# A change to a kernel

A Trainium2 kernel in Tile for eight cores. Each change is traced through the code before it is run; then its result is given, and at the end why.

## The reference

~~~python
import numpy as np
import jax
import jax.numpy as jnp
def _softmax(x, axis=-1):
    return jax.nn.softmax(x, axis=axis)
def _gelu(x):
    return jax.nn.gelu(x, approximate=True)
def _silu(x):
    return jax.nn.silu(x)
def _sigmoid(x):
    return jax.nn.sigmoid(x)
def _layernorm(x, axis=-1, eps=1e-05):
    m = jnp.mean(x, axis=axis, keepdims=True)
    v = jnp.var(x, axis=axis, keepdims=True)
    return (x - m) / jnp.sqrt(v + eps)
def _scatter_add(tgt, idx, src, axis=0):
    return tgt.at[idx].add(src)
def _segment_sum(src, seg, n):
    return jax.ops.segment_sum(src, seg, n)
kernel_name = 'mk_vit_tower_d1_tok_img1024_r4_a5115e'
def setup_float32(seed: int=0):
    np.random.seed(seed)
    _w = jnp.asarray
    def _rec_inputs():
        import jax
        import jax.numpy as jnp
        _rk = jax.random.key(0)
        x = -0.00016672 + 0.999947 * jax.random.normal(jax.random.fold_in(_rk, 1), (64, 3, 96, 96), jnp.float32)
        return x
    x = _rec_inputs()
    def _L0_tok_setup():
        import jax, jax.numpy as jnp
        import numpy as np
        IMG = 96
        P = 16
        C = 3
        D = 256
        B = 64
        key = jax.random.key(0)
        kx, kw, kb = jax.random.split(key, 3)
        fan_in = C * P * P
        bound = 1.0 / np.sqrt(fan_in)
        x = jax.random.normal(kx, (B, C, IMG, IMG), dtype=jnp.float32)
        W = jax.random.uniform(kw, (D, fan_in), dtype=jnp.float32, minval=-bound, maxval=bound)
        b = jax.random.uniform(kb, (D,), dtype=jnp.float32, minval=-bound, maxval=bound)
        return {'x': x, 'W': W, 'b': b}
    _L0_tok_all = _L0_tok_setup()
    _L0_tok_in = {k: v for k, v in _L0_tok_all.items() if k in ('W', 'b')}
    del _L0_tok_all
    def _L0_attn_setup():
        import jax, jax.numpy as jnp
        import numpy as np
        LN_EPS = 1e-05
        NUM_HEAD = 16
        key = jax.random.key(0)
        ks = jax.random.split(key, 10)
        B, S, E = (2, 512, 256)
        sc = 0.02
        return {'x': jax.random.normal(ks[0], (B, S, E), jnp.float32), 'wq': jax.random.normal(ks[1], (E, E), jnp.float32) * sc, 'bq': jax.random.normal(ks[2], (E,), jnp.float32) * sc, 'wk': jax.random.normal(ks[3], (E, E), jnp.float32) * sc, 'bk': jax.random.normal(ks[4], (E,), jnp.float32) * sc, 'wv': jax.random.normal(ks[5], (E, E), jnp.float32) * sc, 'bv': jax.random.normal(ks[6], (E,), jnp.float32) * sc, 'wo': jax.random.normal(ks[7], (E, E), jnp.float32) * sc, 'bo': jax.random.normal(ks[8], (E,), jnp.float32) * sc, 'gamma': jnp.ones((E,), jnp.float32), 'beta': jnp.zeros((E,), jnp.float32)}
    _L0_attn_all = _L0_attn_setup()
    _L0_attn_in = {k: v for k, v in _L0_attn_all.items() if k in ('wq', 'bq', 'wk', 'bk', 'wv', 'bv', 'wo', 'bo', 'gamma', 'beta')}
    del _L0_attn_all
    def _L0_ffn_setup():
        import jax, jax.numpy as jnp
        import numpy as np
        NUM_EXPERTS = 8
        EXPERT_CAPACITY = 2.0
        key = jax.random.key(0)
        k1, k2, k3, k4 = jax.random.split(key, 4)
        B, T, C, H, E = (4, 1024, 256, 1024, NUM_EXPERTS)
        x = jax.random.normal(k1, (B, T, C), jnp.float32)
        gate_w = jax.random.normal(k2, (C, E), jnp.float32) * 0.02
        w1 = jax.random.normal(k3, (E, C, H), jnp.float32) * 0.02
        w2 = jax.random.normal(k4, (E, H, C), jnp.float32) * 0.02
        return {'x': x, 'gate_w': gate_w, 'w1': w1, 'w2': w2}
    _L0_ffn_all = _L0_ffn_setup()
    _L0_ffn_in = {k: v for k, v in _L0_ffn_all.items() if k in ('gate_w', 'w1', 'w2')}
    del _L0_ffn_all
    return {'x': x, 'L0_tok_W': _L0_tok_in['W'], 'L0_tok_b': _L0_tok_in['b'], 'L0_attn_wq': _L0_attn_in['wq'], 'L0_attn_bq': _L0_attn_in['bq'], 'L0_attn_wk': _L0_attn_in['wk'], 'L0_attn_bk': _L0_attn_in['bk'], 'L0_attn_wv': _L0_attn_in['wv'], 'L0_attn_bv': _L0_attn_in['bv'], 'L0_attn_wo': _L0_attn_in['wo'], 'L0_attn_bo': _L0_attn_in['bo'], 'L0_attn_gamma': _L0_attn_in['gamma'], 'L0_attn_beta': _L0_attn_in['beta'], 'L0_ffn_gate_w': _L0_ffn_in['gate_w'], 'L0_ffn_w1': _L0_ffn_in['w1'], 'L0_ffn_w2': _L0_ffn_in['w2']}
def reference_float32(x, L0_tok_W, L0_tok_b, L0_attn_wq, L0_attn_bq, L0_attn_wk, L0_attn_bk, L0_attn_wv, L0_attn_bv, L0_attn_wo, L0_attn_bo, L0_attn_gamma, L0_attn_beta, L0_ffn_gate_w, L0_ffn_w1, L0_ffn_w2):
    import jax
    import jax.numpy as jnp
    def _L0_tok_ref(x, W, b):
        import jax, jax.numpy as jnp
        import numpy as np
        IMG = 96
        P = 16
        C = 3
        D = 256
        B = 64
        Bsz, Cc, H, Wd = x.shape
        gh, gw = (H // P, Wd // P)
        patches = x.reshape(Bsz, Cc, gh, P, gw, P).transpose(0, 2, 4, 1, 3, 5)
        patches = patches.reshape(Bsz, gh * gw, Cc * P * P)
        return jnp.einsum('bnf,df->bnd', patches, W) + b
    def _L0_attn_ref(x, wq, bq, wk, bk, wv, bv, wo, bo, gamma, beta):
        import jax, jax.numpy as jnp
        import numpy as np
        LN_EPS = 1e-05
        NUM_HEAD = 16
        B, S, E = x.shape
        H = NUM_HEAD
        D = E // H
        Q = x @ wq + bq
        K = x @ wk + bk
        V = x @ wv + bv
        Q = Q.reshape(B * H, S, D)
        K = K.reshape(B * H, S, D)
        V = V.reshape(B * H, S, D)
        scores = jnp.einsum('bqd,bkd->bqk', Q, K) / jnp.sqrt(jnp.float32(D))
        attn = jax.nn.softmax(scores, axis=-1)
        ctx = jnp.einsum('bqk,bkd->bqd', attn, V)
        ctx = ctx.reshape(B, S, E)
        out = ctx @ wo + bo
        out = out + x
        mu = jnp.mean(out, axis=-1, keepdims=True)
        var = jnp.var(out, axis=-1, keepdims=True)
        out = (out - mu) * jax.lax.rsqrt(var + LN_EPS) * gamma + beta
        return out
    def _L0_ffn_ref(x, gate_w, w1, w2):
        import jax, jax.numpy as jnp
        import numpy as np
        NUM_EXPERTS = 8
        EXPERT_CAPACITY = 2.0
        B, T, C = x.shape
        E = gate_w.shape[1]
        cap = int(EXPERT_CAPACITY * T / E)
        scores = jnp.einsum('BTC,CE->BTE', x, gate_w)
        probs = jax.nn.softmax(scores, axis=-1)
        probs_et = jnp.transpose(probs, (0, 2, 1))
        top_p, top_idx = jax.lax.top_k(probs_et, cap)
        xin = jnp.take_along_axis(x[:, None, :, :], top_idx[..., None], axis=2)
        h = jax.nn.gelu(jnp.einsum('BElC,ECH->BElH', xin, w1), approximate=False)
        y = jnp.einsum('BElH,EHC->BElC', h, w2)
        y = y * top_p[..., None]
        b_idx = jnp.arange(B)[:, None, None]
        out = jnp.zeros((B, T, C), x.dtype).at[b_idx, top_idx].add(y)
        return out
    h = _L0_tok_ref(x, L0_tok_W, L0_tok_b)
    h = h + _L0_attn_ref(_layernorm(h, axis=-1), L0_attn_wq, L0_attn_bq, L0_attn_wk, L0_attn_bk, L0_attn_wv, L0_attn_bv, L0_attn_wo, L0_attn_bo, L0_attn_gamma, L0_attn_beta)
    h = h + _L0_ffn_ref(_layernorm(h, axis=-1), L0_ffn_gate_w, L0_ffn_w1, L0_ffn_w2)
    return h
_drawn_inputs = setup_float32
def setup_float32(seed=0):
    import zlib
    import numpy as np
    out = dict(_drawn_inputs(seed))
    spreads = {'L0_attn_gamma': (1.0, 0.2), 'L0_attn_beta': (0.0, 0.1)}
    factors = {'L0_attn_wq': 8.0,
     'L0_attn_bq': 8.0,
     'L0_attn_wk': 8.0,
     'L0_attn_bk': 8.0,
     'L0_attn_wv': 5.237,
     'L0_attn_bv': 8.0,
     'L0_attn_wo': 5.009,
     'L0_attn_bo': 4.436,
     'L0_ffn_gate_w': 3.791,
     'L0_ffn_w1': 3.341,
     'L0_ffn_w2': 3.267}
    for name, (base, spread) in spreads.items():
        noise = np.random.default_rng([zlib.crc32(name.encode()), seed]).standard_normal(out[name].shape)
        drawn = base * np.exp(spread * noise) if base else spread * noise
        out[name] = jnp.asarray(drawn.astype(out[name].dtype))
    for name, factor in factors.items():
        out[name] = (out[name] * factor).astype(out[name].dtype)
    return out
def setup_inputs():
    return {k: jnp.asarray(v).astype(jnp.bfloat16) for k, v in setup_float32(0).items()}
def reference(**inputs):
    out = reference_float32(**{k: v.astype(jnp.float32) for k, v in inputs.items()})
    return jax.tree.map(lambda v: v.astype(jnp.bfloat16), out)
~~~

## The kernel

This version passes the check below. Parts that the changes do not touch are left out, as marked.

~~~python
import numpy as np
import ml_dtypes
import concourse.bass as bass
import concourse.tile as tile
from concourse import mybir
from concourse.libnrt import ArmIdentity
from concourse.replica_groups import get_dma_mask_from_physical
ACT = mybir.ActivationFunctionType
ALU = mybir.AluOpType
AX = mybir.AxisListType
BF = mybir.dt.bfloat16
F16 = mybir.dt.float16
# ... lines 13 to 15 left out
def _consts():
# ... lines 17 to 23 left out
    for b in range(2):
        nsel[64 * b:64 * b + 36, 64 * b:64 * b + 64] = -1.0
        kmask[64 * b + 36:64 * b + 64] = -1e30
        dmask[64 * b:64 * b + 36] = np.repeat(np.eye(36), 8, axis=1)
# ... lines 28 to 44 left out
def kernel(tc, ins, outs):
    nc = tc.nc
    out = outs[0]
    x = ins["x"]
    eye, nsel_n, kmask_n, pmask_n, dmask_n, esel_n, iota_n, dm_n, om_n, off_n, rsum_n = _consts()
    bfn, hn = ml_dtypes.bfloat16, np.float16
    V, A, G, T = nc.vector, nc.scalar, nc.gpsimd, nc.tensor
    with (
        tc.tile_pool(name="sb", bufs=1) as sb,
        tc.tile_pool(name="wk", bufs=4) as wk,
    ):
        pool = []
        def newpool(name):
            if pool:
                endpool()
            cm = tc.tile_pool(name=name, bufs=1, space=bass.MemoryType.PSUM)
            pool.append(cm)
            pool.append(cm.__enter__())
            pool.reverse()
        def endpool():
            pool.pop().__exit__(None, None, None)
            pool.pop()
        def pO(shape, dt=F32, name="po"):
            return pool[0].tile(shape, dt, name=name, tag="O", bufs=7)
        def pP(shape, dt=F32, name="pp"):
            return pool[0].tile(shape, dt, name=name, tag="P", bufs=4)
        def pA(shape, dt=F32, name="pa"):
            return pool[0].tile(shape, dt, name=name, tag="A", bufs=3)
        def pB(shape, dt=F32, name="pb"):
            return pool[0].tile(shape, dt, name=name, tag="B", bufs=2)
        def const(arr, dt, name):
            t = sb.tile(list(arr.shape), dt, name=name)
            d = nc.inline_tensor(np.ascontiguousarray(arr), name="c_" + name)
            return t, d
        newpool("ps1")
        def load(arr, dt, name, eng):
            t, d = const(arr, dt, name)
            eng.dma_start(out=t[:], in_=d[:])
            return t
        A.add_instruction(mybir.InstLoadActFuncSet(name=nc.get_next_instruction_name(), act_func_set_id=6, ins=[], outs=[]))
        xp = sb.tile([96, 3, 768], BF, name="xp")
        Wsb = sb.tile([128, 2, 768], BF, name="Wsb")
        Wv = ins["L0_tok_W"].rearrange("(k p) f -> p k f", p=128)
        xv = [x[:, c].rearrange("b (g y) w -> b g (y w)", y=8) for c in range(3)]
        nc.sync.dma_start(out=xp[:, 0], in_=xv[0])
        nc.scalar.dma_start(out=xp[:, 1], in_=xv[1])
        idb = load(eye.astype(bfn), BF, "idb", nc.sync)
        nc.scalar.dma_start(out=xp[:, 2], in_=xv[2])
        nc.sync.dma_start(out=Wsb[:, :, 0:384], in_=Wv[:, :, 0:384])
        nc.scalar.dma_start(out=Wsb[:, :, 384:768], in_=Wv[:, :, 384:768])
        btok = sb.tile([1, 256], BF, name="btok")
        nc.sync.dma_start(out=btok[:], in_=ins["L0_tok_b"][:].unsqueeze(0))
        brow = sb.tile([36, 4, 32], BF, name="brow")
# ... lines 98 to 103 stand in the diff
        nc.sync.dma_start(out=wkr[:], in_=ins["L0_attn_wk"].rearrange("(k p) n -> p k n", p=128))
# ... lines 105 to 123 stand in the diff
        off = load(off_n, F32, "off", nc.sync)
# ... lines 125 to 138 stand in the diff
        onef = sb.tile([1, 32], F32, name="onef")
        V.memset(onef[:], 1.0)
        eps = sb.tile([72, 1], F32, name="eps")
        V.memset(eps[:], 1e-5)
        QC = sb.tile([128, 1184], F16, name="QC")
        KC = sb.tile([128, 1184], F16, name="KC")
        V.memset(QC[:, 1152:1184], 0.0)
        V.memset(KC[:, 1152:1184], 0.0)
        V2 = sb.tile([128, 16, 4, 2, 16], F16, name="V2")
        ones2 = sb.tile([128, 32], F16, name="ones2")
        V.memset(ones2[:], 1.0)
        mx = [sb.tile([128, 4, 8], BF, name=f"mx{i}") for i in range(2)]
        R = [sb.tile([128, 4, 36, 8], BF, name=f"R{i}") for i in range(2)]
        m9 = sb.tile([64, 16], F32, name="m9")
        G.memset(m9[:], -5.0)
        idh = sb.tile([128, 128], F16, name="idh")
        G.tensor_copy(out=idh[:], in_=idb[:])
        wq = sb.tile([128, 2, 16, 32], BF, name="wq")
        G.memset(wq[:, :, :, 16:32], 0.0)
        wkv = sb.tile([128, 2, 16, 32], BF, name="wkv")
        for k in range(2):
            G.tensor_copy(out=wkv[:, k, :, 0:16], in_=wkr[:, k].rearrange("p (j d) -> p j d", d=16))
            G.tensor_copy(out=wkv[:, k, :, 16:32], in_=wvr[:, k].rearrange("p (j d) -> p j d", d=16))
            G.tensor_copy(out=wq[:, k, :, 0:16], in_=wqr[:, k].rearrange("p (j d) -> p j d", d=16))
        Sel = sb.tile([72, 4, 8, 32], F16, name="Sel")
        SelA = sb.tile([72, 3, 8, 64], F16, name="SelA")
        SelB = sb.tile([72, 8, 32], F16, name="SelB")
        hT = [sb.tile([128, 8 * 72 + 16], BF, name=f"hT{e}") for e in range(8)]
        wps = pool[0].tile([128, 512], F32, name="wps", tag="W", bufs=1)
        def warm(n, t=wps, w=512, l=wm):
# ... lines 169 to 174 stand in the diff
        def xtr(c):
            V.tensor_copy(out=xr[:, c].rearrange("q g (y w) -> q y g w", w=16), in_=xp[:, c].rearrange("q (y g w) -> q y g w", g=6, w=16))
            t = pO([128, 6, 96], BF, name="xtp")
            for g in range(6):
                T.transpose(out=t[:, g, :], in_=xr[:, c, g, :], identity=idb[0:96, 0:96])
            (V.tensor_copy if c == 2 else A.copy)(xT[:, c * 2:c * 2 + 2, :].rearrange("p y (b g) -> p g b y", g=6), t[:].rearrange("p g (b y) -> p g b y", y=2))
        def wtr(half):
            t = pO([128, 3, 256], BF, name="wtp")
            for f in range(3):
                for k in range(2):
# ... lines 185 to 190 stand in the diff
        wtr(0)
        wtr(1)
        xn = sb.tile([72, 4, 256], F16, name="xn")
        xnb = sb.tile([72, 4, 256], F16, name="xnb")
        hs = sb.tile([72, 4, 256], F32, name="hs")
        hb = sb.tile([72, 4, 256], F32, name="hb")
        def stats(src, name):
            st = wk.tile([72, 6], F32, name="st", tag="st")
            V.bn_stats(out=st[:], in_=src)
            mv = wk.tile([72, 2], F32, name="mv", tag="mv")
            V.bn_aggr(out=mv[:], in_=st[:])
            lv = wk.tile([72, 1], F32, name="lv", tag="lv")
            A.activation(lv[:], mv[:, 1:2], ACT.Ln, bias=eps[:])
            rs = wk.tile([72, 1], F32, name="rs", tag="rs")
            A.activation(rs[:], lv[:], ACT.Exp, scale=-0.5)
            return mv, rs
        xnT = sb.tile([128, 2, 288], F16, name="xnT")
        hps = []
        def embed(p):
            hp = pO([72, 256], name="hp")
            o = hp[:]
            T.matmul(o, lhsT=ones[:], rhs=btok[:], start=True, stop=False)
            for f in range(6):
                T.matmul(o, lhsT=xT[:, f, p * 72:p * 72 + 72], rhs=WT[:, f, :], start=False, stop=(f == 5))
# ... lines 215 to 221 stand in the diff
            if p % 2 == 0:
                xtt[0] = pO([128, 2, 2, 72], F16, name="xntp")
            t = xtt[0][:, p % 2]
            for k in range(2):
                T.transpose(out=t[:, k], in_=xn[:, p, k * 128:(k + 1) * 128], identity=idh[0:72, 0:72])
            (V.tensor_copy if p < 2 else A.copy)(xnT[:, :, p * 72:p * 72 + 72], t)
        embed(0)
# ... lines 229 to 234 stand in the diff
        for e in range(8):
            G.memset(hT[e][:, 576:592], 0.0)
        bcol = sb.tile([128, 2, 4], F32, name="bcol")
        bt = pO([128, 36], BF, name="bt")
        T.transpose(out=bt[:], in_=brow[:].rearrange("g j r -> g (j r)"), identity=idb[0:36, 0:36])
        V.tensor_copy(out=bcol[:, 0], in_=bt[:, 0:4])
        V.tensor_copy(out=bcol[:, 1], in_=bt[:, 32:36])
# ... lines 242 to 247 stand in the diff
                t = pO([128, 288], name="qk1")
                for k in range(2):
                    T.matmul(t[:], lhsT=w[:, k, 4 * g:4 * g + 4, :].rearrange("f j r -> f (j r)"), rhs=xnT[:, k, :],
                             start=(k == 0), stop=(k == 1))
                if s == 0:
                    V.tensor_scalar(out=QK1[s][:, g, :], in0=t[:], scalar1=bcol[:, s, g:g + 1], scalar2=None, op0=ALU.add)
                else:
                    A.activation(QK1[s][:, g, :], t[:], ACT.Identity, bias=bcol[:, s, g:g + 1])
        for jj in range(4):
            for s, dst in ((0, QC), (1, KC)):
                t = pO([128, 4, 72], name="qk2")
                for p in range(4):
                    T.matmul(t[32 * p:32 * p + 32], lhsT=idh[:, 32 * jj:32 * jj + 32], rhs=QK1[s][:, :, p * 72:p * 72 + 72],
                             start=True, stop=True)
                (V.tensor_copy if s == 0 else A.copy)(
                    dst[:, 0:1152].rearrange("r (t g j) -> r j g t", g=4, j=4)[:, jj], t[:])
        newpool("ps2")
        ctxT = sb.tile([128, 576], F16, name="ctxT")
        PTs = [sb.tile([128, 2, 8, 36], F16, name=f"PT{i}") for i in range(4)]
        tS, tT = {}, {}
        def spots(i):
            for hh in range(8):
                for ab in range(2):
                    for p in range(4):
                        yield hh, ab, p, i * 576 + (hh * 2 + ab) * 36
        def two(name):
            return [pP([128, 2, 512], name=name) for _ in range(2)]
        def doS(i):
            S = tS[i] = two("S")
            for hh, ab, p, c0 in spots(i):
                T.matmul(S[p // 2][64 * ab:64 * ab + 64, p % 2, hh * 36:hh * 36 + 36],
                         lhsT=QC[32 * p:32 * p + 16, c0:c0 + 64], rhs=KC[32 * p:32 * p + 16, c0:c0 + 36], start=True, stop=True)
        def doMax(i):
            S = tS[i]
            for g in range(2):
                V.tensor_reduce(out=mx[i][:, 2 * g:2 * g + 2, :], in_=S[g][:, :, 0:288].rearrange("q p (h k) -> q p h k", k=36),
                                op=ALU.max, axis=AX.X)
        def doR(i):
            for g in range(2):
                V.tensor_tensor(out=R[i][:, 2 * g:2 * g + 2], in0=mx[i][:, 2 * g:2 * g + 2, :].unsqueeze(2).to_broadcast([128, 2, 36, 8]),
                                in1=dmask[:].rearrange("p (q h) -> p q h", h=8).unsqueeze(1).to_broadcast([128, 2, 36, 8]), op=ALU.mult)
        def doST(i):
            ST = tT[i] = tT[i] if i in tT else two("ST")
            for hh, ab, p, c0 in spots(i):
                T.matmul(ST[p // 2][64 * ab:64 * ab + 64, p % 2, hh * 36:hh * 36 + 36],
                         lhsT=KC[32 * p:32 * p + 16, c0:c0 + 64], rhs=QC[32 * p:32 * p + 16, c0:c0 + 36],
                         start=(hh == 0), stop=False, skip_group_check=True)
        def doN(i):
            ST = tT[i]
            for p in range(4):
                T.matmul(ST[p // 2][:, p % 2, 0:288], lhsT=nsel[:], rhs=R[i][:, p].rearrange("q k h -> q h k"),
                         start=False, stop=True, skip_group_check=True)
            for g in range(2):
                A.activation(PTs[2 * i + g][:].rearrange("k p h q -> k p (h q)"), ST[g][:, :, 0:288], ACT.Exp, scale=0.25, bias=kmask[:])
        def doAV(i):
            N, D = two("C")
            for ab in range(2):
                for p in range(4):
                    T.matmul(D[32 * p:32 * p + 32, ab, 0:288], lhsT=ones2[64 * ab:64 * ab + 36, :],
                             rhs=PTs[2 * i + p // 2][64 * ab:64 * ab + 36, p % 2].rearrange("k h q -> k (h q)"), start=True, stop=True)
            for hh in range(8):
                for ab in range(2):
                    for p in range(4):
                        T.matmul(N[32 * p:32 * p + 32, ab, hh * 36:hh * 36 + 36],
                                 lhsT=V2[64 * ab:64 * ab + 36, i * 8 + hh, p].rearrange("k b d -> k (b d)"),
                                 rhs=PTs[2 * i + p // 2][64 * ab:64 * ab + 36, p % 2, hh, :], start=True, stop=True)
            rc = wk.tile([128, 2, 288], F32, name="rc", tag="rc", bufs=2)
            A.activation(rc[:], D[:, :, 0:288], ACT.Ln)
            tp = []
            for par in range(2):
                rp = wk.tile([128, 2, 144], F32, name="rp", tag="rp", bufs=4)
                A.activation(rp[:], rc[:, :, par:288:2], ACT.Exp, scale=-1.0, bias=pmask[:, par:par + 1])
                t = wk.tile([128, 2, 144], F16, name="tp", tag="tp", bufs=4)
                V.tensor_tensor(out=t[:], in0=N[:, :, par:288:2], in1=rp[:], op=ALU.mult)
                tp.append(t)
            V.tensor_tensor(out=ctxT[:, i * 288:i * 288 + 288].rearrange("r (h b c) -> r b h c", h=8, b=2),
                            in0=tp[0][:].rearrange("r b (h c) -> r b h c", h=8), in1=tp[1][:].rearrange("r b (h c) -> r b h c", h=8), op=ALU.add)
        def doV(banks, n0):
            for n, (bk, cnt) in enumerate(banks):
                for m in range(cnt):
                    h8 = n0 + 3 * n + m
                    for ab in range(2):
                        c0 = (h8 * 2 + ab) * 36
                        T.matmul(bk[64 * ab:64 * ab + 64, m * 64:m * 64 + 64], lhsT=KC[:, c0:c0 + 64], rhs=esel[:], start=True, stop=True)
                h0 = n0 + 3 * n
                A.copy(V2[:, h0:h0 + cnt], bk[:, 0:64 * cnt].rearrange("k (h p d) -> k h p d", h=cnt, p=4)
                       .unsqueeze(3).to_broadcast([128, cnt, 4, 2, 16]))
        def spare(tiles):
            return [t[:, b, 288:480] for t in tiles for b in range(2)]
        doS(0)
        doMax(0)
        tT[0] = two("ST")
        doV([(b, 3) for b in spare(tT[0])], 0)
        doST(0)
        doR(0)
        doS(1)
        doN(0)
        doMax(1)
        doR(1)
        sp1 = spare(tS[1])
        doV([(sp1[0], 3), (sp1[1], 1)], 12)
        doST(1)
# ... lines 350 to 448 stand in the diff
        V.max(out=m8[:], in_=pt)
        wr = sb.tile([64, 72], F32, name="wr")
        V.match_replace(out=wr[:], in_to_replace=m8[:], in_values=pt, imm_value=-2.0)
        V.max(out=m9[:, 8:16], in_=wr[:])
        wr2 = sb.tile([64, 72], F32, name="wr2")
        V.match_replace(out=wr2[:], in_to_replace=m9[:, 1:9], in_values=wr[:], imm_value=-2.0)
        selm = sb.tile([64, 72], F32, name="selm")
        V.tensor_scalar(out=selm[:], in0=wr2[:], scalar1=-1.5, scalar2=None, op0=ALU.is_lt)
        cum = sb.tile([64, 72], F32, name="cum")
        V.tensor_tensor_scan(out=cum[:], data0=selm[:], data1=selm[:], initial=off[:], op0=ALU.add, op1=ALU.max)
        code = sb.tile([64, 72], F16, name="code")
        V.tensor_tensor(out=code[:], in0=cum[:], in1=selm[:], op=ALU.mult)
        G.tensor_copy(out=wz[1][0:64, 0:8], in_=code[:, 0:8])
        cd = pB([72, 4, 8], name="cd")
        T.matmul(cd[:].rearrange("t p e -> t (p e)"), lhsT=code[:], rhs=rsum[:], start=True, stop=True)
        warm(2, wt[:, 1], 256, wz[1])
        xin = [[sb.tile([128, 4, 72], F16, name=f"xin{q}{ch}") for ch in range(2)] for q in range(2)]
        for q in range(2):
            for hf in range(2):
                V.tensor_tensor(out=Sel[:, hf * 2:hf * 2 + 2, q * 4:q * 4 + 4, 0:18],
                                in0=cd[:, hf * 2:hf * 2 + 2, q * 4:q * 4 + 4].unsqueeze(3).to_broadcast([72, 2, 4, 18]),
                                in1=iota[:].unsqueeze(1).unsqueeze(1).to_broadcast([72, 2, 4, 18]), op=ALU.is_equal)
            ts = [pA([128, 2, 512], name="xinp")[:, 0], pB([128, 512], name="xinp")]
            for ch in range(2):
                for p in range(4):
                    T.matmul(ts[ch][:, p * 72:p * 72 + 72], lhsT=x2[:, p, ch * 128:(ch + 1) * 128],
                             rhs=Sel[:, p, q * 4:q * 4 + 4, 0:18], start=True, stop=True)
            for ch in range(2):
                (V.tensor_copy if ch == 1 else A.copy)(
                    xin[q][ch][:].rearrange("c e (p s) -> c p e s", s=18),
                    ts[ch][:, 0:288].rearrange("c (p e s) -> c p e s", p=4, s=18))
            for p in range(4):
                dst = SelA[:, p, q * 4:q * 4 + 4, 18 * p:18 * p + 18] if p < 3 else SelB[:, q * 4:q * 4 + 4, 0:18]
                G.tensor_tensor(out=dst, in0=Sel[:, p, q * 4:q * 4 + 4, 0:18],
                                in1=pr[:, p, q * 4:q * 4 + 4].unsqueeze(2).to_broadcast([72, 4, 18]), op=ALU.mult)
        ysA = [sb.tile([128, 256], BF, name=f"ysA{m}") for m in range(4)]
        ysB = [sb.tile([128, 128], BF, name=f"ysB{i}") for i in range(4)]
        mineA = [sb.tile([108, 256], BF, name=f"mineA{g}") for g in range(2)]
        mineB = sb.tile([72, 256], BF, name="mineB")
        everyA = sb.tile([108, 7, 2, 256], BF, name="everyA")
        everyB = sb.tile([72, 7, 256], BF, name="everyB")
        def ffn1(e):
            t = pA([128, 2, 512], name="l1")
            for k8 in range(8):
                for k in range(2):
                    T.matmul(t[:, k8 // 4, (k8 % 4) * 72:(k8 % 4) * 72 + 72], lhsT=w1[:, e, k, k8 * 128:(k8 + 1) * 128],
                             rhs=xin[e // 4][k][:, e % 4, :], start=(k == 0), stop=(k == 1))
            A.activation(hT[e][:, 0:576].rearrange("p (b c) -> p b c", b=2), t[:, :, 0:288], ACT.Gelu)
        def ffn2A(m):
            y = pB([128, 256], name="y")
            for k8 in range(8):
                for e2 in range(2):
                    e = 2 * m + e2
                    T.matmul(y[64 * e2:64 * e2 + 64, :], lhsT=hT[e][:, k8 * 72:k8 * 72 + 64],
                             rhs=w2[:, e, k8, :], start=(k8 == 0), stop=(k8 == 7), skip_group_check=True)
            V.tensor_copy(out=ysA[m][:], in_=y[:])
        yB = []
        def ffn2B(q, ks):
# ... lines 507 to 509 left out
            for k8 in ks:
                for e4 in range(4):
                    e = q * 4 + e4
                    T.matmul(y[32 * e4:32 * e4 + 32, :], lhsT=hT[e][:, k8 * 72 + 54:k8 * 72 + 86],
                             rhs=w2[:, e, k8, :], start=(k8 == 0), stop=(k8 == 7), skip_group_check=True)
# ... lines 515 to 517 left out
        SWT = sb.tile([128, 14, 72], F16, name="SWT")
        def swt():
            swp = pB([128, 14, 72], F16, name="swp")
            for m in range(4):
                for p in range(3):
                    T.transpose(out=swp[:, 3 * m + p, :], in_=SelA[:, p, 2 * m:2 * m + 2, :].rearrange("t e s -> t (e s)"), identity=idh[0:72, 0:72])
            for q in range(2):
                T.transpose(out=swp[:, 12 + q, :], in_=SelB[:, q * 4:q * 4 + 4, :].rearrange("t e s -> t (e s)"), identity=idh[0:72, 0:72])
            V.tensor_copy(out=SWT[:], in_=swp[:])
        fo = []
        def combA(ms):
            for m in ms:
                for g in range(2):
                    if m == 0:
                        fo.append(pA([108, 2, 512], name="fo")[:, 0, 0:256])
                    T.matmul(fo[g], lhsT=SWT[:, 3 * m:3 * m + 3, :].rearrange("s p t -> s (p t)")[:, 108 * g:108 * g + 108], rhs=ysA[m][:],
                             start=(m == 0), stop=(m == 3), skip_group_check=True)
            if ms[-1] == 3:
                for g in range(2):
                    V.tensor_tensor(out=mineA[g][:], in0=fo[g], in1=h2a[:, g], op=ALU.add)
        def combB(q):
            for i in range(2):
                T.matmul(foB[:, i, 0:128], lhsT=SWT[:, 12 + q, :], rhs=ysB[2 * q + i][:], start=(q == 0), stop=(q == 1), skip_group_check=True)
# ... lines 541 to 548 left out
        swt()
        ffn2A(2)
        combA([0, 1])
        ffn2A(3)
        combA([2])
        ffn2B(0, range(4))
        combA([3])
        ffn2B(0, range(4, 8))
        ffn2B(1, range(8))
        foB = pA([72, 2, 512], name="foB")
        combB(0)
        combB(1)
        V.tensor_tensor(out=mineB[:].rearrange("t (i c) -> t i c", i=2), in0=foB[:, :, 0:128], in1=h2[:, 3].rearrange("t (i c) -> t i c", i=2), op=ALU.add)
        endpool()
        ov = out.rearrange("(r b) t c -> r (b t) c", r=8)
        parts = [(everyA[:, :, g], mineA[g][:], ov[:, 108 * g:108 * g + 108, :].rearrange("r q c -> q r c")) for g in range(2)]
        parts.append((everyB[:], mineB[:], ov[:, 216:288, :].rearrange("r q c -> q r c")))
        peers = {int(a.logical): a.pa for a in (ArmIdentity(k, n=128) for k in range(128))}
        with tc.collective(replica_groups=[list(range(8))], shared_outs=[everyA[:], everyB[:]], sems=3) as cc:
            for arm in tc.SwitchCoreId([mybir.EngineType.Pool, mybir.EngineType.SP], n=128):
                rank = arm.logical % 8
                if rank == 0:
                    cc.wait_entry_barrier(synchronizes=[everyA[:], everyB[:]])
                    inc = sum(bin(get_dma_mask_from_physical(peers[arm.logical + r].phys, arm.pa.phys)).count("1") for r in range(1, 8))
                    for sem, (ev, mn, o) in zip(cc.sems, parts):
                        cc.wait_inc(sem, inc, acquire=[ev])
                        nc.sync.dma_start(out=o[:, 0], in_=mn)
                        nc.sync.dma_start(out=o[:, 1:8], in_=ev)
                else:
                    to = peers[arm.logical - rank]
# ... lines 579 to 581 stand in the diff
~~~

## The check

Each version is built for the chip and then run in the instruction-level simulator with its race detector on. The run must end, and the outputs must be finite and agree with the reference within bounds. A version can fail by a data race, a semaphore race, a deadlock, NaN or inf, wrong values, a read of memory that it has not written, or a refusal by the build. The simulator fills memory that was never written with NaN and refuses most reads of bytes that still belong to an earlier tile. Tile gives a tile its slot at its first write; tiles of one tag take their slots in the order in which the code first writes them, while other ready work may be reordered; a deadlock over slots is found when the kernel is built.

## Change 1, to the kernel above

~~~diff
--- before.py
+++ after.py
@@ -98,6 +98,10 @@
         V.memset(brow[:], 0.0)
         for s, o16, nm in ((0, 0, "bq"), (1, 0, "bk"), (1, 16, "bv")):
             nc.sync.dma_start(out=brow[32 * s:32 * s + 4, :, o16:o16 + 16], in_=ins["L0_attn_" + nm].rearrange("(g j d) -> g j d", g=4, j=4))
+        won = sb.tile([128, 2, 256], BF, name="won")
+        nc.sync.dma_start(out=won[:], in_=ins["L0_attn_wo"].rearrange("(k p) n -> p k n", p=128))
+        gw = sb.tile([128, 2, 8], BF, name="gw")
+        nc.sync.dma_start(out=gw[:], in_=ins["L0_ffn_gate_w"].rearrange("(k p) n -> p k n", p=128))
         wqr = sb.tile([128, 2, 256], BF, name="wqr")
         wkr = sb.tile([128, 2, 256], BF, name="wkr")
         wvr = sb.tile([128, 2, 256], BF, name="wvr")
@@ -105,19 +109,14 @@
         nc.sync.dma_start(out=wvr[:], in_=ins["L0_attn_wv"].rearrange("(k p) n -> p k n", p=128))
         nc.sync.dma_start(out=wqr[:], in_=ins["L0_attn_wq"].rearrange("(k p) n -> p k n", p=128))
         rep = {}
-        for nm in ("bo", "gamma", "beta"):
-            rep[nm] = sb.tile([72, 256], BF, name="rep_" + nm)
-            nc.sync.dma_start(out=rep[nm][:], in_=ins["L0_attn_" + nm][:].partition_broadcast(72))
+        for nm, n, src in (("bo", 72, "L0_attn_bo"), ("gamma", 128, "L0_attn_gamma"), ("beta", 72, "L0_attn_beta"), ("btok", 72, "L0_tok_b")):
+            rep[nm] = sb.tile([n, 256], BF, name="rep_" + nm)
+            nc.sync.dma_start(out=rep[nm][:], in_=ins[src][:].partition_broadcast(n))
         esel = load(esel_n.astype(hn), F16, "esel", nc.sync)
         nsel = load(nsel_n.astype(bfn), BF, "nsel", nc.sync)
         pmask = load(pmask_n, F32, "pmask", nc.sync)
         kmask = load(kmask_n, F32, "kmask", nc.sync)
         dmask = load(dmask_n.astype(bfn), BF, "dmask", nc.sync)
-        wor = sb.tile([128, 8, 256], BF, name="wor")
-        for p in range(4):
-            nc.sync.dma_start(out=wor[32 * p:32 * p + 32], in_=ins["L0_attn_wo"].rearrange("(j r) n -> r j n", r=32))
-        gw = sb.tile([128, 2, 8], BF, name="gw")
-        nc.sync.dma_start(out=gw[:], in_=ins["L0_ffn_gate_w"].rearrange("(k p) n -> p k n", p=128))
         dm = load(dm_n, F32, "dm", nc.sync)
         om = load(om_n, F32, "om", nc.sync)
         iota = load(iota_n.astype(np.float32), F32, "iota", nc.sync)
@@ -125,14 +124,30 @@
         rsum = load(rsum_n.astype(hn), F16, "rsum", nc.sync)
         w1 = sb.tile([128, 8, 2, 1024], BF, name="w1")
         w2 = sb.tile([128, 8, 8, 256], BF, name="w2")
-        for e in range(8):
+        W2 = sb.tile([128, 2, 521], F16, name="W2")
+        wor = sb.tile([128, 8, 521], F16, name="wor")
+        wdr = tc.tile_pool(name="dr", bufs=1, space=bass.MemoryType.DRAM)
+        wdram = wdr.__enter__().tile([256, 521], F16, name="wdram")
+        def load1(e):
             nc.sync.dma_start(out=w1[:, e], in_=ins["L0_ffn_w1"][e].rearrange("(k p) h -> p k h", p=128))
-        for e in range(8):
-            nc.sync.dma_start(out=w2[:, e], in_=ins["L0_ffn_w2"][e].rearrange("(k p) c -> p k c", p=128))
+        load1(0)
+        load1(1)
+        def load2():
+            nc.sync.dma_start(out=wdram[:].rearrange("(k p) n -> p k n", p=128), in_=W2[:])
+            for p in range(4):
+                nc.sync.dma_start(out=wor[32 * p:32 * p + 32], in_=wdram[:].rearrange("(j r) n -> r j n", r=32))
+            for e in range(2, 8):
+                load1(e)
+            for e in range(8):
+                nc.sync.dma_start(out=w2[:, e], in_=ins["L0_ffn_w2"][e].rearrange("(k p) c -> p k c", p=128))
         wm = sb.tile([128, 512], BF, name="wm")
         V.memset(wm[:], 0.0)
-        wz = [sb.tile([128, 128], BF, name=f"wz{i}") for i in range(2)]
-        for i in range(2):
+        o256 = sb.tile([128, 128], BF, name="o256")
+        G.memset(o256[:], 1.0 / 256)
+        gwx = sb.tile([128, 2, 9], F16, name="gwx")
+        G.memset(gwx[:], 1.0 / 256)
+        wz = [sb.tile([128, 128], BF, name=f"wz{i}") for i in range(3)]
+        for i in range(3):
             G.memset(wz[i][:], 0.0)
         ones = sb.tile([1, 72], BF, name="ones")
         V.memset(ones[:], 1.0)
@@ -169,6 +184,60 @@
             for _ in range(n):
                 T.matmul(t[:, 0:w], lhsT=l[:, 0:128], rhs=wm[:, 0:w], start=True, stop=True)
         warm(4)
+        jk = [sb.tile([128, 256], BF, name=f"jk{i}") for i in range(2)]
+        wmean = sb.tile([128, 2], F32, name="wmean")
+        bmean = sb.tile([72, 1], F32, name="bmean")
+        boc = sb.tile([72, 256], F16, name="boc")
+        bb = sb.tile([72, 256], F16, name="bb")
+        def wprep():
+            for k in range(2):
+                A.activation(jk[0][:], won[:, k], ACT.Identity, scale=1.0 / 256, accum_out=wmean[:, k:k + 1])
+            A.activation(jk[0][0:72], rep["bo"][:], ACT.Identity, scale=1.0 / 256, accum_out=bmean[:])
+            G.tensor_tensor(out=boc[:], in0=rep["bo"][:], in1=bmean[:].to_broadcast([72, 256]), op=ALU.subtract)
+            G.tensor_tensor(out=W2[:, :, 0:256], in0=won[:], in1=wmean[:].unsqueeze(2).to_broadcast([128, 2, 256]), op=ALU.subtract)
+            G.tensor_tensor(out=W2[:, :, 256:512], in0=W2[:, :, 0:256], in1=rep["gamma"][:].unsqueeze(1).to_broadcast([128, 2, 256]), op=ALU.mult)
+            G.tensor_tensor(out=bb[:], in0=rep["beta"][:], in1=rep["btok"][:], op=ALU.add)
+        gxg = sb.tile([128, 2, 9], F16, name="gxg")
+        S1 = sb.tile([72, 4, 9], F32, name="S1")
+        cT = sb.tile([128, 2, 2, 72], F16, name="cT")
+        def gprep():
+            gm = pO([128, 8], name="gm")
+            for k in range(2):
+                T.matmul(gm[:], lhsT=o256[:], rhs=gw[:, k, :], start=(k == 0), stop=(k == 1))
+            V.tensor_tensor(out=gwx[:, :, 0:8], in0=gw[:], in1=gm[:].unsqueeze(1).to_broadcast([128, 2, 8]), op=ALU.subtract)
+            wg = pO([128, 6, 9], name="wgp")
+            for f in range(6):
+                for k in range(2):
+                    T.matmul(wg[:, f, :], lhsT=Wsb[:, k, f * 128:(f + 1) * 128], rhs=gwx[:, k, :], start=(k == 0), stop=(k == 1))
+            wgs = sb.tile([128, 6, 9], F16, name="wgs")
+            V.tensor_copy(out=wgs[:], in_=wg[:])
+            gt = pO([128, 2, 72], BF, name="gtp")
+            for k in range(2):
+                T.transpose(out=gt[:, k], in_=rep["gamma"][0:72, k * 128:(k + 1) * 128], identity=idb[0:72, 0:72])
+            V.tensor_tensor(out=gxg[:], in0=gwx[:], in1=gt[:, :, 0:1].to_broadcast([128, 2, 9]), op=ALU.mult)
+            ct = pO([128, 2, 2, 72], F16, name="ctp")
+            for i, v in enumerate((boc, bb)):
+                for k in range(2):
+                    T.transpose(out=ct[:, i, k], in_=v[:, k * 128:(k + 1) * 128], identity=idh[0:72, 0:72])
+            A.copy(cT[:], ct[:])
+            s1 = pO([72, 4, 9], name="s1p")
+            for p in range(4):
+                for k in range(2):
+                    T.matmul(s1[:, p, :], lhsT=cT[:, 1, k, :], rhs=gwx[:, k, :], start=(k == 0), stop=False)
+                for f in range(6):
+                    T.matmul(s1[:, p, :], lhsT=xT[:, f, p * 72:p * 72 + 72], rhs=wgs[:, f, :], start=False, stop=(f == 5))
+            V.tensor_copy(out=S1[:], in_=s1[:])
+            wt_ = pO([128, 2, 256], F16, name="wotp")
+            for k in range(2):
+                for n in range(2):
+                    T.transpose(out=wt_[:, n, k * 128:(k + 1) * 128], in_=W2[:, k, 256 + n * 128:256 + (n + 1) * 128], identity=idh[:])
+            wts = sb.tile([128, 2, 256], F16, name="wts")
+            A.copy(wts[:], wt_[:])
+            wog = pO([128, 2, 9], name="wogp")
+            for k in range(2):
+                for n in range(2):
+                    T.matmul(wog[:, k, :], lhsT=wts[:, n, k * 128:(k + 1) * 128], rhs=gwx[:, n, :], start=(n == 0), stop=(n == 1))
+            V.tensor_copy(out=W2[:, :, 512:521], in_=wog[:])
         xT = sb.tile([128, 6, 288], BF, name="xT")
         xr = sb.tile([96, 3, 6, 128], BF, name="xr")
         WT = sb.tile([128, 6, 256], BF, name="WT")
@@ -185,6 +254,7 @@
                     T.transpose(out=t[:, f, k * 128:(k + 1) * 128],
                                 in_=Wsb[:, k, (half * 3 + f) * 128:(half * 3 + f + 1) * 128], identity=idb[:])
             (V.tensor_copy if half == 0 else A.copy)(WT[:, half * 3:half * 3 + 3, :], t[:])
+        wprep()
         xtr(0)
         xtr(1)
         xtr(2)
@@ -215,7 +285,7 @@
             mv, rs = stats(o, "1")
             V.tensor_scalar(out=xn[:, p], in0=o, scalar1=mv[:, 0:1], scalar2=rs[:], op0=ALU.subtract, op1=ALU.mult)
             A.copy(hs[:, p], o)
-            G.tensor_tensor(out=xnb[:, p], in0=xn[:, p], in1=rep["bo"][:], op=ALU.add)
+            G.tensor_tensor(out=xnb[:, p], in0=xn[:, p], in1=boc[:], op=ALU.add)
             G.tensor_tensor(out=hb[:, p], in0=hs[:, p], in1=rep["beta"][:], op=ALU.add)
         xtt = {}
         def xntr(p):
@@ -229,6 +299,9 @@
         embed(1)
         embed(2)
         embed(3)
+        xng = sb.tile([72, 4, 256], F16, name="xng")
+        for p in range(4):
+            G.tensor_tensor(out=xng[:, p], in0=xnb[:, p], in1=rep["gamma"][0:72], op=ALU.mult)
         G.memset(Sel[:], 0.0)
         G.memset(SelA[:], 0.0)
         G.memset(SelB[:], 0.0)
@@ -242,6 +315,8 @@
         for p in range(4):
             xntr(p)
             warm(2 if p < 3 else 0)
+        gprep()
+        load2()
         QK1 = [sb.tile([128, 4, 288], F16, name=f"QK1_{s}") for s in range(2)]
         for g in range(4):
             for s, w in ((0, wq), (1, wkv)):
@@ -350,99 +425,93 @@
         doN(1)
         doAV(0)
         doAV(1)
-        opt = [pP([72, 2, 512], name="ops") for _ in range(2)]
-        ops = [opt[p // 2][:, p % 2, 0:256] for p in range(4)]
+        opt = [pP([128, 2, 512], name="ops") for _ in range(2)]
+        ops = [opt[p // 2][0:72, p % 2, 0:256] for p in range(4)]
         for p in range(4):
             T.matmul(ops[p], lhsT=idh[0:72, 0:72], rhs=xnb[:, p], start=True, stop=False, skip_group_check=True)
+        G.tensor_copy(out=wz[2][:, 0:8], in_=PTs[3][:, 0, 0, 0:8])
+        warm(9, opt[0][:, 0, 256:512], 256, wz[2])
         h2 = sb.tile([72, 4, 256], F32, name="h2")
         x2 = sb.tile([72, 4, 256], F16, name="x2")
-        x2T = sb.tile([128, 2, 288], F16, name="x2T")
         ctv = ctxT[:].rearrange("r (t j) -> r j t", j=8)
         for j in range(8):
             for p in range(4):
-                T.matmul(ops[p], lhsT=ctv[32 * p:32 * p + 32, j, :], rhs=wor[32 * p:32 * p + 32, j, :],
+                T.matmul(ops[p], lhsT=ctv[32 * p:32 * p + 32, j, :], rhs=wor[32 * p:32 * p + 32, j, 0:256],
                          start=False, stop=(j == 7), skip_group_check=True)
-        def col(nm):
-            return sb.tile([72, 4], F32, name=nm)
-        def bstats(src, mv):
+        ogt = [pP([72, 2, 512], name="ogs") for _ in range(2)]
+        ogs = [ogt[p // 2][:, p % 2] for p in range(4)]
+        for p in range(4):
+            T.matmul(ogs[p][:, 0:256], lhsT=idh[0:72, 0:72], rhs=xng[:, p], start=True, stop=False, skip_group_check=True)
+            for k in range(2):
+                T.matmul(ogs[p][:, 256:265], lhsT=xnT[:, k, p * 72:p * 72 + 72], rhs=gxg[:, k, :], start=(k == 0), stop=False, skip_group_check=True)
+            for k in range(2):
+                T.matmul(ogs[p][:, 256:265], lhsT=cT[:, 0, k, :], rhs=gxg[:, k, :], start=False, stop=False, skip_group_check=True)
+        for j in range(8):
+            for p in range(4):
+                T.matmul(ogs[p][:, 0:265], lhsT=ctv[32 * p:32 * p + 32, j, :], rhs=wor[32 * p:32 * p + 32, j, 256:521],
+                         start=False, stop=(j == 7), skip_group_check=True)
+        mv = sb.tile([72, 2, 2], F32, name="mvA")
+        va = sb.tile([72, 2], F32, name="va")
+        lA = [sb.tile([72, 2], F32, name=f"lA{g}") for g in range(2)]
+        rA = [sb.tile([72, 2], F32, name=f"rA{g}") for g in range(2)]
+        for p in (0, 1):
             st = wk.tile([72, 6], F32, name="st", tag="st")
-            V.bn_stats(out=st[:], in_=src)
-            V.bn_aggr(out=mv, in_=st[:])
-        def rsq(mv, rs, lv, p0, n):
-            A.activation(lv[:, p0:p0 + n], mv[:, p0:p0 + n, 1], ACT.Ln, bias=eps[:])
-            A.activation(rs[:, p0:p0 + n], lv[:, p0:p0 + n], ACT.Exp, scale=-0.5)
-        mvA = sb.tile([72, 4, 2], F32, name="mvA")
-        mvB = sb.tile([72, 4, 2], F32, name="mvB")
-        lvA, rsA, lvB, rsB, nmA, nmB = (col(n) for n in ("lvA", "rsA", "lvB", "rsB", "nmA", "nmB"))
-        t1 = sb.tile([72, 4, 256], F32, name="t1")
-        def nmr(nm, mv, rs, p):
-            V.scalar_tensor_tensor(out=nm[:, p:p + 1], in0=mv[:, p, 0:1], scalar=-1.0, in1=rs[:, p:p + 1], op0=ALU.mult, op1=ALU.mult)
-        def lnT(p):
-            V.scalar_tensor_tensor(out=t1[:, p], in0=ops[p], scalar=mvA[:, p, 0:1], in1=rep["gamma"][:], op0=ALU.subtract, op1=ALU.mult)
-        def lnH(p):
-            V.scalar_tensor_tensor(out=h2[:, p], in0=t1[:, p], scalar=rsA[:, p:p + 1], in1=hb[:, p], op0=ALU.mult, op1=ALU.add)
-            bstats(h2[:, p], mvB[:, p])
-        ngm = col("ngm")
-        gs = col("gs")
+            V.bn_stats(out=st[:], in_=ops[p])
+            V.bn_aggr(out=mv[:, p], in_=st[:])
+        for p in (2, 3):
+            A.activation(jk[0][0:72], ops[p], ACT.Square, scale=1.0 / 16, accum_out=va[:, p - 2:p - 1])
+        for g, src in ((0, mv[:, :, 1]), (1, va[:])):
+            A.activation(lA[g][:], src, ACT.Ln, bias=eps[:])
+            A.activation(rA[g][:], lA[g][:], ACT.Exp, scale=-0.5)
+        sx = sb.tile([72, 4, 9], F32, name="sx")
+        nm = [sb.tile([72, 1], F32, name=f"nm{p}") for p in range(4)]
+        vb = sb.tile([72, 4], F32, name="vb")
+        for p in range(4):
+            rs = rA[p // 2][:, p % 2:p % 2 + 1]
+            V.scalar_tensor_tensor(out=sx[:, p], in0=ogs[p][:, 256:265], scalar=rs, in1=S1[:, p], op0=ALU.mult, op1=ALU.add)
+            V.tensor_scalar(out=nm[p][:], in0=sx[:, p, 8:9], scalar1=-1.0, scalar2=None, op0=ALU.mult)
+            V.scalar_tensor_tensor(out=h2[:, p], in0=ogs[p][:, 0:256], scalar=rs, in1=hb[:, p], op0=ALU.mult, op1=ALU.add)
+            A.activation(jk[1][0:72], h2[:, p], ACT.Square, bias=nm[p][:], accum_out=vb[:, p:p + 1])
+        smx = sb.tile([72, 4], F32, name="smx")
+        V.tensor_reduce(out=smx[:], in_=sx[:, :, 0:8], op=ALU.max, axis=AX.X)
+        lx = sb.tile([72, 4, 8], F32, name="lx")
+        V.tensor_tensor(out=lx[:], in0=sx[:, :, 0:8], in1=smx[:].unsqueeze(2).to_broadcast([72, 4, 8]), op=ALU.subtract)
+        lB = sb.tile([72, 4], F32, name="lB")
+        rB = sb.tile([72, 4], F32, name="rB")
+        A.activation(lB[:], vb[:], ACT.Ln, scale=1.0 / 256, bias=eps[:])
+        A.activation(rB[:], lB[:], ACT.Exp, scale=-0.5)
+        lz = sb.tile([72, 4, 8], F32, name="lz")
+        V.tensor_tensor(out=lz[:], in0=lx[:], in1=rB[:].unsqueeze(2).to_broadcast([72, 4, 8]), op=ALU.mult)
         ge = sb.tile([72, 4, 8], F32, name="ge")
-        def lnX(p, act):
-            if act:
-                nmr(nmB, mvB, rsB, p)
-                A.activation(x2[:, p], h2[:, p], ACT.Identity, scale=rsB[:, p:p + 1], bias=nmB[:, p:p + 1])
-            else:
-                V.tensor_scalar(out=x2[:, p], in0=h2[:, p], scalar1=mvB[:, p, 0:1], scalar2=rsB[:, p:p + 1], op0=ALU.subtract, op1=ALU.mult)
-        def lnG(p):
-            xpt = pP([128, 2, 72], F16, name="x2tp")
-            sct = pP([72, 8], F32, name="sc")
-            for k in range(2):
-                T.transpose(out=xpt[:, k], in_=x2[:, p, k * 128:(k + 1) * 128], identity=idh[0:72, 0:72])
-            V.tensor_copy(out=x2T[:, :, p * 72:p * 72 + 72], in_=xpt[:])
-            for k in range(2):
-                T.matmul(sct[:], lhsT=x2T[:, k, p * 72:p * 72 + 72], rhs=gw[:, k, :], start=(k == 0), stop=(k == 1))
-            V.tensor_reduce(out=ngm[:, p:p + 1], in_=sct[:], op=ALU.max, axis=AX.X, negate=True)
-            A.activation(ge[:, p], sct[:], ACT.Exp, bias=ngm[:, p:p + 1], accum_out=gs[:, p:p + 1])
+        A.activation(ge[:], lz[:], ACT.Exp)
+        gs = sb.tile([72, 4], F32, name="gs")
+        V.tensor_reduce(out=gs[:], in_=ge[:], op=ALU.add, axis=AX.X)
+        nb = sb.tile([72, 4], F32, name="nb")
         for p in range(4):
-            bstats(ops[p], mvA[:, p])
-        rsq(mvA, rsA, lvA, 0, 4)
-        for p in (2, 3, 1):
-            lnT(p)
-        nmr(nmA, mvA, rsA, 0)
-        A.activation(t1[:, 0], ops[0], ACT.Identity, scale=rsA[:, 0:1], bias=nmA[:, 0:1])
-        G.tensor_tensor(out=t1[:, 0], in0=t1[:, 0], in1=rep["gamma"][:], op=ALU.mult)
-        G.tensor_tensor(out=h2[:, 0], in0=t1[:, 0], in1=hb[:, 0], op=ALU.add)
-        lnH(2)
-        lnH(3)
-        rsq(mvB, rsB, lvB, 2, 2)
-        lnH(1)
-        lnX(2, False)
-        lnX(3, False)
-        bstats(h2[:, 0], mvB[:, 0])
-        rsq(mvB, rsB, lvB, 0, 2)
-        lnG(2)
-        lnG(3)
-        lnX(1, False)
-        lnX(0, True)
-        lnG(1)
-        lnG(0)
+            G.tensor_tensor(out=nb[:, p:p + 1], in0=nm[p][:], in1=rB[:, p:p + 1], op=ALU.mult)
         h2a = sb.tile([108, 2, 256], F32, name="h2a")
-        nc.sync.dma_start(out=h2a[36:108, 1], in_=h2[:, 2])
         nc.sync.dma_start(out=h2a[0:72, 0], in_=h2[:, 0])
         nc.sync.dma_start(out=h2a[72:108, 0], in_=h2[0:36, 1])
         nc.sync.dma_start(out=h2a[0:36, 1], in_=h2[36:72, 1])
+        nc.sync.dma_start(out=h2a[36:108, 1], in_=h2[:, 2])
         newpool("ps3")
         ptt = pA([128, 2, 512], name="pt")
         pt = ptt[0:64, 0, 0:72]
         for i in range(2):
             T.matmul(pt[32 * i:32 * i + 32], lhsT=onef[:], rhs=om[:, i * 72:i * 72 + 72], start=True, stop=False, skip_group_check=True)
         wt = pA([128, 2, 512], name="wt")
+        x2t = [x2[:, p] for p in range(4)]
+        for p in range(3):
+            A.activation(x2t[p], h2[:, p], ACT.Identity, scale=rB[:, p:p + 1], bias=nb[:, p:p + 1])
         dmy = sb.tile([72, 1], F32, name="dmy")
-        A.activation(dmy[:], ge[:, 0, 0:1], ACT.Gelu)
+        A.activation(dmy[:], x2[:, 2, 0:1], ACT.Gelu)
         V.reciprocal(out=gs[:], in_=gs[:])
         pr = sb.tile([72, 4, 8], F32, name="pr")
         V.tensor_tensor(out=pr[:], in0=ge[:], in1=gs[:].unsqueeze(2).to_broadcast([72, 4, 8]), op=ALU.mult)
         for i in range(2):
             T.matmul(pt[32 * i:32 * i + 32], lhsT=pr[:].rearrange("t p e -> t (p e)"), rhs=dm[:, i * 72:i * 72 + 72],
                      start=False, stop=True, skip_group_check=True)
+        V.tensor_scalar(out=x2t[3], in0=h2[:, 3], scalar1=nm[3][:], scalar2=rB[:, 3:4], op0=ALU.add, op1=ALU.mult)
         G.tensor_copy(out=wz[0][0:72, 0:32], in_=pr[:].rearrange("t p e -> t (p e)"))
         warm(10, wt[:, 0], 256, wz[0])
         m8 = sb.tile([64, 8], F32, name="m8")
@@ -579,3 +648,4 @@
                     for sem, (ev, mn, o) in zip(cc.sems, parts):
                         cc.remote_dma(ev[:, rank - 1], mn, remote_sem=sem, pid=to.pnc, routing_id=to.rid,
                                       dma_engine_mask=get_dma_mask_from_physical(arm.pa.phys, to.phys))
+        wdr.__exit__(None, None, None)
~~~

### Trace

1. Hunks in order.
- Loads: adds `won`; `gw` moves earlier; `rep["gamma"]` grows to 128 rows; `rep["btok"]` is new; the direct bf16 `wor` load goes.
- `W2` [128,2,521] F16, `wor` [128,8,521] F16 and the DRAM tile `wdram` are new; `load2` stores W2 to DRAM, reads it back four times, then loads the rest of w1 and w2.
- `o256`, `gwx` and a third `wz` are added.
- `wprep` and `gprep` are defined, with seven pO tiles (tag O) in gprep.
- Calls: `wprep()` before `xtr(0)`; `gprep()` and `load2()` after `xntr`. `xnb` now adds `boc`; `xng` is new.
- The layernorm/gating tail is rewritten: `opt` becomes 128 partitions, `warm(9, opt[0][:, 0, 256:512], ...)` is added, and two tag-P tiles `ogs` hold 265 columns per bank.
- x2 moves after `newpool("ps3")`; `wdr.__exit__` comes at the end.

2. W2 and its round trip. `wprep` writes W2 columns 0:256 and 256:512 on GpSimd; `gprep` writes 512:521 on Vector. `load2()` follows both in the code, so all 521 columns are written before `out=wdram..., in_=W2[:]`. The view `(j r) n -> r j n` with r=32 gives j=8, matching `wor[32*p:32*p+32]` of [32,8,521]. One queue does not order a DMA's read after an earlier DMA's write, but `wdram` is a pool tile, so the read-after-write gets a semaphore. No unwritten bytes here.

3. Are the new operands legal? `Wsb` (bf16) against `gwx` (F16) mixes two 2-byte types, as `wq` against `xnT` already does. Transposes keep their dtype: `gt` is BF with idb; `ct` and `wt_` are F16 with idh. GpSimd operands (`boc`, `W2`, `bb`, `xng`, `nb`) are all SBUF. Vector operations take one PSUM input at most: `gxg` takes `gt`, `sx` takes `ogs`, h2 takes `ogs`. Accumulator outputs `wmean`, `bmean`, `va`, `vb` are F32. Square, Identity, Ln and Exp need at most a table load. That closes legality.

4. PSUM slots. In ps1, O has 7 one-bank slots and W one. gprep's largest tile is `wotp`: 2*256*2 = 1024 bytes, one bank. Each is read by a Vector or Scalar operation that waits for nothing later in that chain (gm→gwx→wgp→wgs; gt→gxg; ct→cT; s1; wt_→wts→wog). In ps2, P has 4 slots of two banks; `opt` takes two and `ogt` two, replacing C tiles whose readers end in ctxT. The ctxT matmuls wait on those readers, not the other way round. No cycle appears.

5. First writes of new names. `gwx` column 8 comes from the memset and 0:8 from gprep. `cT[:,0]` is boc transposed, `cT[:,1]` bb. `S1` accumulates bb and patches per p, finishing p before starting p+1. `wz[2]` is memset, then columns 0:8 are copied from PTs[3]; its product with the zero `wm` is zero. x2[:,2] is written before `dmy` reads it. `h2a` sources come after h2. SBUF growth is mostly wor +4240, W2 2084, won 1024, xng 2048 and a few KiB of small tiles.

6. The algebra, assuming accumulation works. W is centred by row means, boc has mean zero and xn has mean about zero, so Square with scale 1/16 sums to the variance for p=2,3. gxg column 8 is gamma/256, so `ogs[:,264]` holds the mean of the gamma-weighted part. Intended `ogs[p][:,0:256]` is xng + ctx @ (W2·gamma); multiplied by rs, plus hb, it gives h2. The scheme is sound on paper.

7. Which matmuls in `opt[0]` carry `start=True`? `ops[0]` is partitions 0:72, columns 0:256 of bank 0, opened with `T.matmul(ops[p], ..., rhs=xnb[:, p], start=True, stop=False, ...)`. Then `warm(9, opt[0][:, 0, 256:512], 256, wz[2])` issues nine matmuls with `start=True, stop=True` to columns 256:512 of the same bank, all 128 partitions. By the Trainium skill's PSUM page, a first matmul clears the written bits of the entire 2 KiB bank in every quadrant it writes, without touching data. Bits of columns 0:256 are therefore clear afterwards.

8. What follows on that bank? At j=0, p=0: `T.matmul(ops[0], ..., start=False)`. Bits clear, so the 72x256 product overwrites the xnb residual; j=1..7 then add. `ops[0]` ends as ctx @ W2 alone. Can the warm run be placed elsewhere? The xnb matmul is the tile's first write, and warm waits only on PTs[3], which precedes ctxT; the j loop waits on ctxT. In the natural order warm lies between. The variance of p=0, hence rA[0][:,0], is then wrong.

9. The same question for `ogs`. For each p: `T.matmul(ogs[p][:, 0:256], ..., rhs=xng[:, p], start=True, stop=False)`, then `T.matmul(ogs[p][:, 256:265], ..., start=(k == 0), ...)`. `ogs[p]` is one bank of 512 F32 columns, and both writes are on partitions 0:72, quadrants 0 to 2. At k=0 the second start clears bits of columns 0:256 as well. The k=1 and cT matmuls have start False and set bits for 256:265 only.
 - First trip, p=0: bits after the group are set for 256:265, clear for 0:256.
 - p=3: identical in its own bank.
 - j=0: `ogs[p][:, 0:265]` with start False overwrites 0:256 and adds to 256:265. j=7: adds.
 So `ogs[p][:,0:256]` loses xng for all four p; the gate columns keep theirs.

10. Does the passing code rest on the same whole-bank rule? `doST` uses `start=(hh == 0)` and start False for hh=1..7 on columns 36:288 that S tiles previously wrote. Those later writes overwrite only if the hh=0 start cleared the whole bank. This agrees with the page. `skip_group_check=True` switches off the group complaint, so nothing reports the overlap.

11. Size of the effect. The lost residual is (xn + boc)·gamma, unit scale times gamma, multiplied by rs and added into h2, the layer's main output. The mean used for x2 (sx column 8) still includes it, so x2 and vb are also off; logits are scaled by a wrong rB, and expert choice may shift. Values stay finite: Ln sees non-negative sums with eps.

12. Remaining places: `h2a` DMAs are reordered only; the remote section is unchanged; the wdr exit comes after its last reader. Nothing fails earlier than the numbers.

13. Ranking: step 9 is certain, since both starts are ordered through one TensorE queue and the xng write is the first in its bank of the tile; step 8 adds the wrong variance for p=0. Neither raises an error. The forecast is a run that ends with finite outputs far outside the bounds.

Verdict before the run: it gives wrong values (chance of passing: 4 in 100).

### Result

The version gave wrong values.

~~~text
AssertionError: relative error 3.303368e-01 > 2e-2
assert 0.3303367728049944 < 0.02
~~~

## Trying a fix

Steps 7 to 9 found it: the second `start=True` in a bank with an open group loses `xnb` for `ops[0]` and `xng` for every `ogs[p]`, hence relative error 3.303368e-01 against 2e-2. A repair keeps warm-up starts off quadrants 0 to 2 and leaves one start per `ogs` bank.

~~~diff
--- before.py
+++ after.py
@@ -431,5 +431,6 @@
             T.matmul(ops[p], lhsT=idh[0:72, 0:72], rhs=xnb[:, p], start=True, stop=False, skip_group_check=True)
         G.tensor_copy(out=wz[2][:, 0:8], in_=PTs[3][:, 0, 0, 0:8])
-        warm(9, opt[0][:, 0, 256:512], 256, wz[2])
+        for _ in range(9):
+            T.matmul(opt[0][96:128, 0, 256:512], lhsT=wz[2][:, 0:32], rhs=wm[:, 0:256], start=True, stop=True)
         h2 = sb.tile([72, 4, 256], F32, name="h2")
         x2 = sb.tile([72, 4, 256], F16, name="x2")
@@ -444,5 +445,5 @@
             T.matmul(ogs[p][:, 0:256], lhsT=idh[0:72, 0:72], rhs=xng[:, p], start=True, stop=False, skip_group_check=True)
             for k in range(2):
-                T.matmul(ogs[p][:, 256:265], lhsT=xnT[:, k, p * 72:p * 72 + 72], rhs=gxg[:, k, :], start=(k == 0), stop=False, skip_group_check=True)
+                T.matmul(ogs[p][:, 256:265], lhsT=xnT[:, k, p * 72:p * 72 + 72], rhs=gxg[:, k, :], start=False, stop=False, skip_group_check=True)
             for k in range(2):
                 T.matmul(ogs[p][:, 256:265], lhsT=cT[:, 0, k, :], rhs=gxg[:, k, :], start=False, stop=False, skip_group_check=True)
~~~

The `xng` start clears the whole bank in quadrants 0 to 2, so the first `gxg` product overwrites columns 256:265 and the rest adds. The nine warm-up matmuls now touch only quadrant 3, which no `ops` group uses. Both residuals survive. No tile or byte is added. The remaining risk is a second fault in the new algebra or F16 rounding of the gate logits that changes expert choice; recounting the algebra found none. Chance of passing: 88 in 100.

The patched version passed the check.

By the rule both residuals now survive, and the check finds no second fault; the patched version was not run on a chip. The patch cures the fault without adding a wait. It gives up width: each warm-up matmul writes 32 output partitions instead of 128. Neither hunk was run alone, so the pass does not show whether the `warm` loss by itself would have broken the bound.

## Why change 1 failed

The Trainium skill's PSUM page gives the rule: a matmul with `start=True` clears the written bits of its whole 2 KiB bank in the 32-partition quadrants it writes, and keeps the data. Disjoint columns give no shelter; a separate quadrant does. A chip is harmed too, since the page measures this on trn2 with no error raised. In the earlier kernel the `ops` banks took no second start after `xnb`.

The trace in hindsight. The forecast was right. Step 9 decided it, and step 8 named the second loss; the patched version has neither. Step 10 is false in "that S tiles previously wrote": P has 4 slots, `tS[0]` takes two, and `tT[0] = two("ST")` takes the other two, which no S tile in `ps2` had used. The `doV` matmuls had written columns 288:480 of those banks first. For `tT[0]` the starts of those `doV` matmuls had already cleared the bits of columns 36:288, so the `hh == 0` start was not needed for that there. The whole-bank rule that the step draws on stands. How much of the error each loss contributes was not run. The doubts of steps 2 to 6 about slots, legality, first writes and the algebra are settled for the simulator by the patched version's pass.

To carry over. When a change puts a second matmul group, or filler matmuls, into a PSUM bank and quadrant whose group is still accumulating, check that only the first matmul issued there carries `start=True`, even when the columns are disjoint.
